# Softmax normalisation of the first attention, with the group-norm steps and the row-max turn rescheduled around it

A Trainium2 kernel in raw Bass, reviewed for correctness before it was run.

## The reference

~~~python
import numpy as np
import jax
import jax.numpy as jnp
def _softmax(x, axis=-1):
    return jax.nn.softmax(x, axis=axis)
def _gelu(x):
    return jax.nn.gelu(x, approximate=True)
def _silu(x):
    return jax.nn.silu(x)
def _sigmoid(x):
    return jax.nn.sigmoid(x)
def _layernorm(x, axis=-1, eps=1e-5):
    m = jnp.mean(x, axis=axis, keepdims=True)
    v = jnp.var(x, axis=axis, keepdims=True)
    return (x - m) / jnp.sqrt(v + eps)
def _scatter_add(tgt, idx, src, axis=0):
    return tgt.at[idx].add(src)
def _segment_sum(src, seg, n):
    return jax.ops.segment_sum(src, seg, n)
kernel_name = 'mk_conv_attn_hybrid_d2_conv_nchw128_4fc5e9'
def setup_inputs(seed: int = 0):
    np.random.seed(seed)
    _w = jnp.asarray
    def _rec_inputs():
        import jax
        import jax.numpy as jnp
        _gk = jax.random.key(seed)
        x = -0.0005207 + 1.001 * jax.random.normal(jax.random.fold_in(_gk, 1), (4, 128, 64, 64), jnp.float32)
        return x
    x = _rec_inputs()
    def _L0_conv_setup():
        import jax, jax.numpy as jnp
        import numpy as np
        def _prelu(x, a):
            return jnp.where(x >= 0, x, a * x)
        def _conv1x1(x, w, b, a):
            y = jnp.einsum('oc,nchw->nohw', w, x) + b[None, :, None, None]
            return _prelu(y, a)
        key = jax.random.key(seed)
        ks = jax.random.split(key, 8)
        N, C, H, W = (4, 128, 64, 64)
        Cr = C // 2
        sC = 1.0 / np.sqrt(C)
        x = jax.random.normal(ks[0], (N, C, H, W), dtype=jnp.float32)
        w1 = jax.random.normal(ks[1], (Cr, C), dtype=jnp.float32) * sC
        b1 = jnp.zeros((Cr,), dtype=jnp.float32)
        a1 = jnp.asarray(0.25, dtype=jnp.float32)
        w2 = jax.random.normal(ks[2], (Cr, C), dtype=jnp.float32) * sC
        b2 = jnp.zeros((Cr,), dtype=jnp.float32)
        a2 = jnp.asarray(0.25, dtype=jnp.float32)
        wa = jax.random.normal(ks[3], (C, C), dtype=jnp.float32) * sC
        ba = jnp.zeros((C,), dtype=jnp.float32)
        aa = jnp.asarray(0.25, dtype=jnp.float32)
        return {'x': x, 'w1': w1, 'b1': b1, 'a1': a1, 'w2': w2, 'b2': b2, 'a2': a2, 'wa': wa, 'ba': ba, 'aa': aa}
    _L0_conv_all = _L0_conv_setup()
    _L0_conv_in = {k: v for k, v in _L0_conv_all.items() if k in ('w1', 'b1', 'a1', 'w2', 'b2', 'a2', 'wa', 'ba', 'aa', )}
    del _L0_conv_all
    def _L1_attn_setup():
        import jax, jax.numpy as jnp
        import numpy as np
        SCALE_DIM = 128
        key = jax.random.key(seed)
        inputs = jax.random.normal(key, (16, 2048, 128), dtype=jnp.float32)
        return {'inputs': inputs}
    _L1_attn_all = _L1_attn_setup()
    _L1_attn_in = {k: v for k, v in _L1_attn_all.items() if k in ()}
    del _L1_attn_all
    def _L1_ffn_setup():
        import jax, jax.numpy as jnp
        import numpy as np
        BN_EPS = 1e-05
        key = jax.random.key(seed)
        k1, k2, k3 = jax.random.split(key, 3)
        B, T, I, H = (64, 2048, 128, 128)
        x = jax.random.normal(k1, (B, T, I), dtype=jnp.float32)
        W = jax.random.normal(k2, (H, I), dtype=jnp.float32) * (1.0 / np.sqrt(I))
        V = jnp.linalg.qr(jax.random.normal(k3, (H, H), dtype=jnp.float32))[0]
        gamma = jnp.ones((H,), dtype=jnp.float32)
        beta = jnp.zeros((H,), dtype=jnp.float32)
        return {'x': x, 'W': W, 'V': V, 'gamma': gamma, 'beta': beta}
    _L1_ffn_all = _L1_ffn_setup()
    _L1_ffn_in = {k: v for k, v in _L1_ffn_all.items() if k in ('W', 'V', 'gamma', 'beta', )}
    del _L1_ffn_all
    return {
        "x": x,
        "L0_conv_w1": _L0_conv_in["w1"],
        "L0_conv_b1": _L0_conv_in["b1"],
        "L0_conv_a1": _L0_conv_in["a1"],
        "L0_conv_w2": _L0_conv_in["w2"],
        "L0_conv_b2": _L0_conv_in["b2"],
        "L0_conv_a2": _L0_conv_in["a2"],
        "L0_conv_wa": _L0_conv_in["wa"],
        "L0_conv_ba": _L0_conv_in["ba"],
        "L0_conv_aa": _L0_conv_in["aa"],
        "L1_ffn_W": _L1_ffn_in["W"],
        "L1_ffn_V": _L1_ffn_in["V"],
        "L1_ffn_gamma": _L1_ffn_in["gamma"],
        "L1_ffn_beta": _L1_ffn_in["beta"],
    }
def reference(x, L0_conv_w1, L0_conv_b1, L0_conv_a1, L0_conv_w2, L0_conv_b2, L0_conv_a2, L0_conv_wa, L0_conv_ba, L0_conv_aa, L1_ffn_W, L1_ffn_V, L1_ffn_gamma, L1_ffn_beta):
    import jax
    import jax.numpy as jnp
    def _L0_conv_ref(x, w1, b1, a1, w2, b2, a2, wa, ba, aa):
        import jax, jax.numpy as jnp
        import numpy as np
        def _prelu(x, a):
            return jnp.where(x >= 0, x, a * x)
        def _conv1x1(x, w, b, a):
            y = jnp.einsum('oc,nchw->nohw', w, x) + b[None, :, None, None]
            return _prelu(y, a)
        N, C, H, W = x.shape
        HW = H * W
        e1 = _conv1x1(x, w1, b1, a1).reshape(N, -1, HW)
        e2 = _conv1x1(x, w2, b2, a2).reshape(N, -1, HW)
        asm = _conv1x1(x, wa, ba, aa).reshape(N, C, HW)
        score = jnp.einsum('nci,ncj->nij', e1, e2)
        score = jax.nn.softmax(score, axis=2)
        out = jnp.einsum('nij,ncj->nci', score, asm)
        return out.reshape(N, C, H, W)
    def _L1_attn_ref(inputs):
        import jax, jax.numpy as jnp
        import numpy as np
        SCALE_DIM = 128
        scores = jnp.einsum('bsd,btd->bst', inputs, inputs) / jnp.sqrt(jnp.asarray(inputs.shape[-1], inputs.dtype))
        att = jax.nn.softmax(scores, axis=-1)
        return jnp.einsum('bst,btd->bsd', att, inputs)
    def _L1_ffn_ref(x, W, V, gamma, beta):
        import jax, jax.numpy as jnp
        import numpy as np
        BN_EPS = 1e-05
        B, T, H = (x.shape[0], x.shape[1], W.shape[0])
        Wx = jnp.einsum('bti,hi->bth', x, W)
        flat = Wx.reshape(B * T, H)
        mean = jnp.mean(flat, axis=0)
        var = jnp.var(flat, axis=0)
        Wx = ((flat - mean) * jax.lax.rsqrt(var + BN_EPS) * gamma + beta).reshape(B, T, H)
        Vt = V.T
        def step(yt, wx_t):
            yt = jax.nn.sigmoid(wx_t + yt @ Vt)
            return (yt, yt)
        y0 = jnp.zeros((B, H), dtype=Wx.dtype)
        _, ys = jax.lax.scan(step, y0, jnp.swapaxes(Wx, 0, 1))
        return jnp.swapaxes(ys, 0, 1)
    def _gn(v, G=32, eps=1e-5):
        B_, C_, H_, W_ = v.shape
        g = v.reshape(B_, G, C_ // G, H_, W_)
        m = jnp.mean(g, axis=(2, 3, 4), keepdims=True)
        s = jnp.var(g, axis=(2, 3, 4), keepdims=True)
        return ((g - m) / jnp.sqrt(s + eps)).reshape(v.shape)
    def _ln_c(v, eps=1e-6):
        m = jnp.mean(v, axis=1, keepdims=True)
        s = jnp.var(v, axis=1, keepdims=True)
        return (v - m) / jnp.sqrt(s + eps)
    def _ln_t(v, eps=1e-5):
        m = jnp.mean(v, axis=-1, keepdims=True)
        s = jnp.var(v, axis=-1, keepdims=True)
        return (v - m) / jnp.sqrt(s + eps)
    def _to_tokens(v):
        B_, C_, H_, W_ = v.shape
        return v.reshape(B_, C_, H_ * W_).transpose(0, 2, 1)
    def _from_tokens(t, like):
        B_, C_, H_, W_ = like.shape
        return t.transpose(0, 2, 1).reshape(B_, C_, H_, W_)
    x = x + _L0_conv_ref(_gn(x), L0_conv_w1, L0_conv_b1, L0_conv_a1, L0_conv_w2, L0_conv_b2, L0_conv_a2, L0_conv_wa, L0_conv_ba, L0_conv_aa)
    t = _to_tokens(x)
    t = t + _L1_attn_ref(_ln_t(t))
    t = t + _L1_ffn_ref(_ln_t(t), L1_ffn_W, L1_ffn_V, L1_ffn_gamma, L1_ffn_beta)
    x = _from_tokens(t, x)
    return x
_drawn_inputs = setup_inputs
def setup_inputs(seed=0):
    import zlib
    import numpy as np
    out = dict(_drawn_inputs(seed))
    spreads = {'L0_conv_b1': (0.0, 0.1),
     'L0_conv_b2': (0.0, 0.1),
     'L0_conv_ba': (0.0, 0.1),
     'L1_ffn_gamma': (1.0, 0.6),
     'L1_ffn_beta': (0.0, 0.8)}
    factors = {}
    for name, (base, spread) in spreads.items():
        noise = np.random.default_rng([zlib.crc32(name.encode()), seed]).standard_normal(out[name].shape)
        drawn = base * np.exp(spread * noise) if base else spread * noise
        out[name] = jnp.asarray(drawn.astype(out[name].dtype))
    for name, factor in factors.items():
        out[name] = (out[name] * factor).astype(out[name].dtype)
    return out
~~~

## The kernel before

This version passed the check below.

Parts that the change does not touch are left out, as marked.

~~~python
import concourse.bass as bass
from concourse import mybir
from contextlib import ExitStack
from math import log
F32 = mybir.dt.float32
F16 = mybir.dt.float16
I32 = mybir.dt.int32
ACT = mybir.ActivationFunctionType
ALU = mybir.AluOpType
AX = mybir.AxisListType
def hybrid_kernel(nc, x, w1, b1, a1, w2, b2, a2, wa, ba, aa, W, V, gamma, beta, out):
    B, C, T = x.shape
    CH = w1.shape[0]
    BLK = 512
    NB = T // BLK
    NP = T // 256
    GROUP = C // 32
    HALF = BLK // 2
    LIFT = 6.0 * log(2.0)
    MROW = 64.0
    ROWMAX = float(C) ** 0.5
    LEN = 32
    CHUNKS = T // LEN
    WARM = 12
    COLS = B * CHUNKS
    NG = 2
    GC = COLS // NG
    GB = B // NG
    CLOSE = 2.0 ** -18
    assert C == 128 and CH == 64 and T == 4096 and B == 4 and COLS == 512
    with ExitStack() as ctx:
        def sb(name, shape, dt=F32):
            return ctx.enter_context(nc.sbuf_tensor(name, shape, dt))
        def signal(name):
            return ctx.enter_context(nc.semaphore(name))
        X = sb("X", [C, B * T])
        REG = sb("REG", [C, 32768])
        def f32(at, n):
            return REG[:, at:at + n]
        def f16(at, n):
            return REG[:, at:at + n // 2].bitcast(F16)
        SET = 12288
        key_a = [f16(s * SET, T) for s in range(2)]
# ... lines 44 to 52 left out
        WORK = 2 * SET
# ... lines 54 to 61 left out
        WX_SLOT = [1, 3, 0, 2]
# ... lines 63 to 69 left out
        group_mean = sb("group_mean", [C, C])
        scratch = sb("scratch", [C, 4, BLK])
        ones = sb("ones", [C, C])
        zero = sb("zero", [C, 1])
        ba_row = sb("ba_row", [1, C])
# ... lines 75 to 82 left out
        gn_w = sb("gn_w", [C, 5])
        w_s = scratch[:, 1, 0:3 * C].rearrange("p (j c) -> p j c", c=C)
        bias_s = sb("bias_s", [C, 4])
        ba_s = scratch[0:1, 1, 3 * C:4 * C]
        lane_st = sb("lane_st", [C, 16, 6])
        lane_mv = sb("lane_mv", [C, 16, 2])
        lane_w = sb("lane_w", [C, 3, 16])
        bn_st = sb("bn_st", [C, B * NB, 6])
        bn_mv = sb("bn_mv", [C, 10])
        part_max = scratch[:, 3, 0:16]
        tile_max = scratch[:, 3, 16:20]
        m_hi = scratch[0:4, 3, 64:128].bitcast(F16)
        m_lo = scratch[0:4, 3, 128:192].bitcast(F16)
        lane_bank = (7, 6, 0, 1)
        lane_x = [scratch[:, 0, :], scratch[:, 1, :], f32(WORK, BLK), f32(WORK + 512, BLK)]
        lane_t = [scratch[:, 2, :], scratch[:, 3, :], f32(WORK + 1024, BLK), f32(WORK + 1536, BLK)]
        y_began = scratch[:, 0, :]
        z_buf = scratch[:, 1, :]
        gap = sb("gap", [C, 4])
        flag = sb("flag", [1, 1], I32)
        PS = ctx.enter_context(nc.psum_tensor("PS", [C, 8 * BLK], F32))
        def bank(j, n=1):
            return PS[:, j * BLK:(j + n) * BLK]
        o_bank, mx_bank, small_bank = bank(4), bank(5, 2), bank(7)
        proj_bank = [bank(j) for j in (0, 1, 2, 3, 5, 6)]
        x_loaded = [signal(f"x_loaded{b}") for b in range(B)]
# ... lines 109 to 117 left out
        gn_counted = signal("gn_counted")
        gn_scaled = signal("gn_scaled")
        gn_shift = signal("gn_shift")
        gn_done = signal("gn_done")
        proj_done = signal("proj_done")
        relu_done = signal("relu_done")
# ... lines 124 to 134 left out
        m_hi_made = signal("m_hi_made")
        m_ready = signal("m_ready")
        m_moved = signal("m_moved")
        scores_ready = signal("scores_ready")
        hi_ready = signal("hi_ready")
        full_ready = signal("full_ready")
        lo_ready = signal("lo_ready")
        pv_done = signal("pv_done")
        sum_added = signal("sum_added")
        o_copied = signal("o_copied")
        sums_folded = signal("sums_folded")
        sums_ready = signal("sums_ready")
        inv_made = signal("inv_made")
        o_normed = signal("o_normed")
        x_updated = signal("x_updated")
        lanes = range(4)
        lane_staged = [signal(f"lane_staged{l}") for l in range(2)]
        lane_turned = [signal(f"lane_turned{l}") for l in lanes]
        lane_step = [signal(f"lane_step{l}") for l in lanes]
        lane_normed = [signal(f"lane_normed{l}") for l in lanes]
        lane_back = [signal(f"lane_back{l}") for l in lanes]
        lane_copied = [signal(f"lane_copied{l}") for l in lanes]
# ... lines 157 to 179 left out
        GUESS = float(0x5f3759df)
        RSQRT = 12
        STEPS = RSQRT + 2
# ... lines 183 to 189 left out
        LAST = [[(l, B - 1, (B * NB, (B - 1) * NB, 0, 0)[l] + r, 4 * r + l) for l in lanes] for r in range(NB // 4)]
        LEAD = 24
        PAUSE = NB - 2
# ... lines 193 to 199 left out
        def wx_cols(b, q):
            return bass.ds(WX_SLOT[b] * T + q * BLK, BLK)
        def before(m, ib):
            return (m, ib - 1) if not isinstance(ib, int) or ib else (m - 1, NB - 1)
        SEQ = CHUNKS - 1
# ... lines 205 to 211 left out
        def _(sp):
# ... lines 213 to 228 left out
            for b in range(B):
                with sp.Fori(0, NB) as ib:
                    for row, part in ((CH, m_hi), (CH + 1, m_lo)):
                        if row == CH:
                            sp.wait_ge(m_ready, b * NB + ib + 1)
                        sp.dma_start(query_b[b % 2][row:row + 1, blk(ib)].rearrange("o (t p) -> o t p", p=128),
                                     part).then_inc(m_moved, 16)
            for b in range(B):
                sp.wait_ge(out_ready, b + 1)
                sp.dma_start(out[b], X[:, b * T:(b + 1) * T]).then_inc(stored, 16)
            sp.wait_ge(stored, 16 * B)
        W_LOADS = 16 * (8 + 3 + 3 + 3)
        @block.tensor
        def _(pe):
            pe.sem_inc(proj_done, 1)
# ... lines 244 to 246 left out
            for j in range(5):
                last = nc.tensor.transpose(PS[:, j * C:(j + 1) * C], w_in[:, j, :], ident[:, :])
            last.then_inc(w_turned, 1)
            nc.tensor.matmul(small_bank[:, 0:3], ones[0:1, :], a_row[0:1, 0:3], start=True, stop=True) \
                .then_inc(w_turned, 1)
            pe.wait_ge(w_ready, 1)
            pe.wait_ge(alpha_ready, 1)
            def gn_group(b):
                if b:
                    pe.wait_ge(o_normed, (b - 1) * NB + 1)
                pe.wait_ge(gn_sums, b + 1)
                nc.tensor.matmul(small_bank[:, 0:2], group_mean[:, :], gn_ms[:, :], start=True, stop=True) \
                    .then_inc(gn_mean, 1)
            def gn_biases(b):
                if b:
                    pe.wait_ge(m_ready, (b - 1) * NB + 2)
                pe.wait_ge(gn_scaled, b + 1)
                shift = gn_w[:, 3:4]
                nc.tensor.matmul(small_bank[:, 0:1], w1_t, shift, start=True, stop=True)
                nc.tensor.matmul(small_bank[:, 1:2], w2_t, shift, start=True, stop=True)
                nc.tensor.matmul(small_bank[0:1, 128:256], shift, wa_t, start=True, stop=True).then_inc(gn_shift, 1)
            def prepare(b):
                pe.wait_ge(gn_done, b + 1)
                if b:
                    done = ((b - 1) * NB + PAUSE) * 16
                    pe.wait_ge(full_ready, done + 1)
                    pe.wait_ge(mx_read, done + LEAD)
                for q in range(NB):
                    h, x_q = q % 2, X[:, b * T + q * BLK:b * T + (q + 1) * BLK]
                    pe.wait_ge(relu_done, b * NB + q)
                    nc.tensor.matmul(proj_bank[3 * h], w_s[:, 0, :], x_q, start=True, stop=True) \
                        .then_inc(proj_done, 1)
                    nc.tensor.matmul(proj_bank[3 * h + 1], w_s[:, 1, :], x_q, start=True, stop=True) \
                        .then_inc(proj_done, 1)
                    for t in range(4):
                        o = proj_bank[3 * h + 2][:, t * C:(t + 1) * C]
                        nc.tensor.matmul(o, x_q[:, t * 128:(t + 1) * 128], w_s[:, 2, :], start=True, stop=False)
                        last = nc.tensor.matmul(o, ones[0:1, :], ba_s, start=False, stop=True)
                    last.then_inc(proj_done, 1)
                pe.wait_ge(query_split, (b + 1) * NB + 2)
                pe.wait_ge(value_split, (b + 1) * NB + 2)
            def max_scores(b, ib, p):
                v = b * 128 + ib * 16 + p
                pe.wait_ge(mx_read, v)
                for t in range(2):
                    last = nc.tensor.matmul(mx_bank[:, t * BLK:(t + 1) * BLK],
                                            query_a[b % 2][:, bass.ds(ib * BLK + p // 4 * 128, 128)],
                                            key_a[b % 2][:, (p % 4 * 2 + t) * BLK:(p % 4 * 2 + t + 1) * BLK],
                                            start=True, stop=True)
                last.then_inc(mx_ready, 1)
            def turn_max(g):
                pe.wait_ge(max_found, g + 1)
                nc.tensor.transpose(small_bank[0:4, 0:128], tile_max, ident[:, :]).then_inc(max_turned, 1)
            def products(m):
                s = m % 2
# ... lines 302 to 317 left out
            def weigh(m, ib, p):
# ... lines 319 to 321 left out
                if p == 0:
                    pe.wait_ge(o_copied, m * NB + ib)
                for v in (v_hi, v_lo):
                    for t in range(2):
                        j = 2 * p + t
                        nc.tensor.matmul(o_bank, v[:, j * 128:(j + 1) * 128], p_hi[p % 4][:, t * BLK:(t + 1) * BLK],
                                         start=(p == 0 and t == 0 and v is v_hi), stop=False)
                pe.wait_ge(lo_ready, n + 2)
                for t in range(2):
                    j = 2 * p + t
                    last = nc.tensor.matmul(o_bank, v_hi[:, j * 128:(j + 1) * 128],
                                            p_lo[p % 2][:, t * BLK:(t + 1) * BLK],
                                            start=False, stop=(p == NP - 1 and t == 1))
                last.then_inc(pv_done, 1)
            def column_sums(m, ib, others=()):
                nb = m * NB + ib
                pe.wait_ge(sums_folded, nb + 1)
                pe.wait_ge(o_normed, nb + 1)
                for sem, events in others:
                    pe.wait_ge(sem, events)
                nc.tensor.matmul(small_bank, ones[:, :], sum_end, start=True, stop=True).then_inc(sums_ready, 1)
            def lane_turn(l, x_q, j, staged):
                if staged:
                    pe.wait_ge(lane_staged[l], j + 1)
                pe.wait_ge(lane_stored[l], j)
                for t in range(4):
                    last = nc.tensor.transpose(bank(lane_bank[l])[:, t * 128:(t + 1) * 128],
                                               x_q[:, t * 128:(t + 1) * 128], ident[:, :])
                last.then_inc(lane_turned[l], 1)
            def lane_return(l, j):
                pe.wait_ge(lane_normed[l], j + 1)
                for t in range(4):
                    last = nc.tensor.transpose(bank(lane_bank[l])[:, t * 128:(t + 1) * 128],
                                               lane_t[l][:, t * 128:(t + 1) * 128], ident[:, :])
                last.then_inc(lane_back[l], 1)
            def lane_product(l, kind, b, q, j):
                if kind == "tokens":
                    pe.wait_ge(t_lo_ready, j + 1)
                    turned = bank(lane_bank[l]).bitcast(F16)
                    for part, src in enumerate((t_hi, t_lo)):
                        for t in range(4):
                            last = nc.tensor.transpose(turned[:, part * BLK + t * 128:part * BLK + (t + 1) * 128],
                                                       src[b % 2][:, bass.ds(q * BLK + t * 128, 128)],
                                                       ident16[:, :])
                else:
                    pe.wait_ge(lane_copied[l], ffn_job(l, j) + 1)
                    last = nc.tensor.matmul(bank(lane_bank[l]), W_t, lane_x[l], start=True, stop=True)
                last.then_inc(lane_done[l], 1)
            def attend(m, follows):
                def body(ib):
                    has_before = follows or not isinstance(ib, int) or ib > 0
                    resumes = m + 1 < B and isinstance(ib, int) and ib == PAUSE
                    pm, pb = before(m, ib)
                    nb = m * NB + ib
                    chained = m < B - 1 or m == B - 1 and not (isinstance(ib, int) and ib == NB - 1)
                    others = []
                    if m < B - 1 and not (isinstance(ib, int) and ib == 0):
                        others.append((gn_done, m + 2))
                    for l, kind, b, j0 in jobs(m):
                        if kind == "tokens":
                            others.append((lane_normed[l], j0 + ib + 1))
                    for p in range(NP):
                        scores(m, ib, p)
                        unit = max_unit(m, ib, p)
                        if unit:
                            max_scores(*unit)
                        if p >= 2:
                            weigh(m, ib, p - 2)
                        elif has_before and not resumes:
                            weigh(pm, pb, NP + p - 2)
                        if has_before:
                            if p == 6:
                                column_sums(pm, pb, others)
                        norms_next = m + 1 < B and isinstance(ib, int) and ib == 0
                        if p == 9 and norms_next:
                            gn_group(m + 1)
                        if p == 11 and chained:
                            pe.wait_ge(o_normed, nb + 1)
                            if norms_next:
                                pe.wait_ge(gn_scaled, m + 2)
                            turn_max(nb + 1)
                        for l, kind, b, j0 in jobs(m):
                            j = j0 + ib
                            if p == 2 + 6 * l:
                                lane_turn(l, lane_x[l], j, True)
                            if p == 12 and kind == "ffn":
                                lane_return(l, j)
                            if p == (13 if kind == "tokens" else 14):
                                if kind == "tokens":
                                    pe.wait_ge(o_normed, nb + 1)
                                    if chained:
                                        pe.wait_ge(m_ready, nb + 2)
                                lane_product(l, kind, b, ib, j)
                        if p == 14 and norms_next:
                            gn_biases(m + 1)
                body(0)
                if m < B:
                    with pe.Fori(1, PAUSE) as ib:
                        body(ib)
                    if m + 1 < B:
                        weigh(m, PAUSE - 1, NP - 2)
                        weigh(m, PAUSE - 1, NP - 1)
                        prepare(m + 1)
                    body(PAUSE)
                    body(PAUSE + 1)
                else:
                    with pe.Fori(1, NB) as ib:
                        body(ib)
            def finish(m):
                weigh(m, NB - 1, NP - 2)
                weigh(m, NB - 1, NP - 1)
                column_sums(m, NB - 1)
            gn_group(0)
            gn_biases(0)
            prepare(0)
            for v in range(LEAD):
                max_scores(0, v // 16, v % 16)
                if v == 17:
                    turn_max(0)
            for m in range(2 * B):
                if m >= B:
                    pe.wait_ge(lane_stored[0], (m - B + 1) * NB)
                attend(m, follows=m > 0)
            finish(2 * B - 1)
            pe.wait_ge(x_updated, 2 * B * NB)
            for batch_jobs in LAST:
                for l, b, j, q in batch_jobs:
# ... lines 449 to 463 left out
            pe.wait_ge(gap_ready, 1)
            nc.tensor.transpose(small_bank[0:1, 0:128], gap[:, 0:1], ident[:, :]).then_inc(gap_max, 1)
            pe.wait_ge(flag_ready, 1)
            far = pe.value_load(flag[0:1, 0:1], min_val=0, max_val=1)
            DONE = WARM + LEN
# ... lines 469 to 476 left out
        def _(act):
# ... lines 478 to 485 left out
            def prepare(b):
                s = b % 2
                act.wait_ge(gn_done, b + 1)
                if b:
                    done = ((b - 1) * NB + PAUSE) * 16
# ... lines 491 to 529 left out
            def copy_out(m, ib):
                nb = m * NB + ib
                act.wait_ge(pv_done, (nb + 1) * 16 + 3)
                act.wait_ge(o_normed, nb + 1)
                nc.scalar.activation(o_copy, o_bank, ACT.Copy).then_inc(o_copied, 1)
            def attend(m, follows):
                scale = 1.0 if m < B else C ** -0.5
# ... lines 537 to 590 left out
            DONE = WARM + LEN
# ... lines 592 to 598 left out
        def _(dve):
# ... lines 600 to 605 left out
            def link(ins):
                ins.then_inc(dve_step, 1)
                steps[0] += 1
                dve.wait_ge(dve_step, steps[0])
            def rsqrt(src, v, y, w, after_each, guess=True, rounds=3):
                if guess:
                    after_each(nc.vector.tensor_scalar(v, src, 1e-5, None, ALU.add))
# ... lines 613 to 616 left out
                for _ in range(rounds):
# ... lines 618 to 620 left out
                    after_each(nc.vector.scalar_tensor_tensor(out=y, in0=w, scalar=1.5, in1=y, op0=ALU.add,
                                                              op1=ALU.mult))
            def gn_count(b, q):
                nc.vector.bn_stats(gn_st[:, q, :], X[:, b * T + q * BLK:b * T + (q + 1) * BLK]).then_inc(gn_counted, 1)
            def gn_channels(b):
# ... lines 626 to 628 left out
                nc.vector.tensor_copy(gn_ms[:, 0:1], mean)
                link(nc.vector.tensor_tensor(gn_w[:, 2:3], mean, mean, ALU.mult))
                nc.vector.tensor_tensor(gn_ms[:, 1:2], var, gn_w[:, 2:3], ALU.add).then_inc(gn_sums, 1)
            def gn_scale(b):
                dve.wait_ge(gn_mean, b + 1)
                link(nc.vector.tensor_copy(gn_ms[:, :], small_bank[:, 0:2]))
                link(nc.vector.tensor_tensor(gn_w[:, 2:3], gn_ms[:, 0:1], gn_ms[:, 0:1], ALU.mult))
                link(nc.vector.tensor_tensor(gn_w[:, 0:1], gn_ms[:, 1:2], gn_w[:, 2:3], ALU.subtract))
                rsqrt(gn_w[:, 0:1], gn_w[:, 0:1], gn_w[:, 1:2], gn_w[:, 2:3], link)
                nc.vector.tensor_scalar(w_s[:, :, :].rearrange("p j c -> p (j c)"),
                                        w_t[:, 0:3, :].rearrange("p j c -> p (j c)"), gn_w[:, 1:2], None, ALU.mult)
                nc.vector.scalar_tensor_tensor(out=gn_w[:, 3:4], in0=gn_ms[:, 0:1], scalar=-1.0, in1=gn_w[:, 1:2],
                                               op0=ALU.mult, op1=ALU.mult).then_inc(gn_scaled, 1)
            def gn_bias(b):
                dve.wait_ge(gn_shift, b + 1)
                link(nc.vector.tensor_tensor(bias_s[:, 0:2], bias12[:, :], small_bank[:, 0:2], ALU.add))
                nc.vector.tensor_scalar(bias_s[:, 2:4], bias_s[:, 0:2], -1.0, None, ALU.mult)
                nc.vector.tensor_tensor(ba_s, ba_row[0:1, :], small_bank[0:1, 128:256], ALU.add) \
                    .then_inc(gn_done, 1)
            def prepare(b):
                s = b % 2
                if b:
                    done = ((b - 1) * NB + PAUSE) * 16
                    dve.wait_ge(sum_added, done + 1)
                    dve.wait_ge(lo_ready, done + 1)
                with dve.Fori(0, NB // 2) as i:
                    for h in range(2):
                        n = b * NB + 2 * i + h
                        q = blk(2 * i + h)
                        dve.wait_ge(relu_done, n + 2)
                        for j in range(3):
                            last = nc.vector.scalar_tensor_tensor(out=pos[h][j], in0=neg[j], scalar=neg_a[:, j:j + 1],
                                                                  in1=pos[h][j], op0=ALU.mult, op1=ALU.add)
                        last.then_inc(act_done, 1)
                        dve.wait_ge(act_done, n + 2)
# ... lines 664 to 667 left out
                        dve.wait_ge(key_copied, n + 1)
                        nc.vector.tensor_tensor(key_a[s][CH:C, q], key[CH:C, :], hi_tmp[CH:C, :], ALU.subtract) \
                            .then_inc(key_split, 1)
                    for h in range(2):
# ... lines 672 to 674 left out
                        nc.vector.tensor_tensor(query_b[s][0:CH, q], pos[h][0][0:CH, :], query_a[s][0:CH, q],
                                                ALU.subtract).then_inc(query_split, 1)
            def reduce_max(b, ib, p):
                v = b * 128 + ib * 16 + p
# ... lines 679 to 687 left out
            def split_max(g):
                dve.wait_ge(max_turned, g + 1)
                dve.wait_ge(m_moved, 32 * g)
                turned = small_bank[0:4, 0:128]
                nc.vector.tensor_scalar(m_hi, turned, -1.0 / MROW, None, ALU.mult).then_inc(m_hi_made, 1)
                dve.wait_ge(m_hi_made, g + 1)
                nc.vector.scalar_tensor_tensor(out=m_lo, in0=turned, scalar=-1.0 / MROW, in1=m_hi,
                                               op0=ALU.mult, op1=ALU.subtract).then_inc(m_ready, 1)
            dve.wait_ge(x_loaded[0], 16)
            for q in range(NB):
                gn_count(0, q)
            gn_channels(0)
            dve.wait_ge(w_ready, 1)
            gn_scale(0)
            gn_bias(0)
            dve.wait_ge(alpha_ready, 1)
            def invert(m, ib, half):
                nb = m * NB + ib
                hs = slice(half * HALF, (half + 1) * HALF)
                dve.wait_ge(sums_ready, nb + 1)
                dve.wait_ge(x_updated, nb)
                nc.vector.reciprocal(o_norm[:, hs], small_bank[:, hs]).then_inc(inv_made, 1)
            def normalise(m, ib):
                nb = m * NB + ib
                dve.wait_ge(inv_made, 2 * nb + 2)
                dve.wait_ge(o_copied, nb + 1)
                nc.vector.tensor_tensor(o_norm, o_norm, o_copy, ALU.mult).then_inc(o_normed, 1)
            def lane_stats(l, j, done):
                dve.wait_ge(lane_turned[l], j + 1)
                for t in range(4):
                    last = nc.vector.bn_stats(lane_st[:, 4 * l + t, :], bank(lane_bank[l])[:, t * 128:(t + 1) * 128])
                last.then_inc(lane_step[l], 1)
                dve.wait_ge(lane_step[l], done + 1)
                nc.vector.tensor_copy(lane_w[:, 2, 4 * l:4 * l + 4], lane_st[:, 4 * l:4 * l + 4, 1])
# ... lines 722 to 724 left out
                dve.wait_ge(lane_step[l], done + 2)
            def lane_rsqrt(l, j, part):
                done = [2 + 6 * part]
                def after_each(ins):
                    ins.then_inc(lane_step[l], 1)
# ... lines 730 to 732 left out
                rsqrt(lane_mv[:, mine, 1], lane_w[:, 0, mine], lane_w[:, 1, mine], lane_w[:, 2, mine], after_each,
                      guess=part == 0, rounds=1 + part)
                assert done[0] == (8, STEPS)[part]
            def lane_norm(l, j):
                for t in range(4):
# ... lines 738 to 741 left out
            def lane_lo(l, b, q, j):
                dve.wait_ge(t_hi_ready, j + 1)
                nc.vector.tensor_tensor(t_lo[b % 2][:, blk(q)], lane_t[l], t_hi[b % 2][:, blk(q)], ALU.subtract) \
                    .then_inc(t_lo_ready, 1)
            def lane_count(l, b, q, j):
                dve.wait_ge(lane_stored[l], j + 1)
                nc.vector.bn_stats(bn_st[:, bass.ds(b * NB + q, 1), :], wx[:, wx_cols(b, q)]).then_inc(wx_counted, 1)
            def attend(m, follows):
                def body(ib):
                    has_before = follows or not isinstance(ib, int) or ib > 0
                    chained = m < B - 1 or m == B - 1 and not (isinstance(ib, int) and ib == NB - 1)
                    norms_next = m + 1 < B and isinstance(ib, int) and ib == 0
                    for p in range(NP):
                        n = m * 128 + ib * 16 + p
                        unit = max_unit(m, ib, p)
                        if unit:
                            reduce_max(*unit)
                        if p == 7 and chained:
                            find_max(m * NB + ib + 1)
                        dve.wait_ge(full_ready, n + 2)
                        dve.wait_ge(pv_done, n + 2)
                        nc.vector.tensor_tensor(p_lo[p % 2], p_full[p % 2], p_hi[p % 4], ALU.subtract) \
                            .then_inc(lo_ready, 1)
                        if has_before:
                            if p in (6, 7):
                                invert(*before(m, ib), p - 6)
                            if p == 8:
                                normalise(*before(m, ib))
                        for l, kind, b, j0 in jobs(m):
                            j = j0 + ib
                            if p == 2 + 6 * l:
                                lane_stats(l, j, j * STEPS)
                            if p == 3 + 6 * l:
                                lane_rsqrt(l, j, 0)
                            if p == 4 + 6 * l:
                                lane_rsqrt(l, j, 1)
                            if p == 5 + 6 * l:
                                lane_norm(l, j)
                            if p == 9 and kind == "tokens":
                                lane_lo(l, b, ib, j)
                            if p == 15 and kind == "ffn":
                                lane_count(l, b, ib, j)
                        if p == 12 and chained:
                            split_max(m * NB + ib + 1)
                        if norms_next:
                            if p == 0:
                                dve.wait_ge(x_loaded[m + 1], 16)
                            if p < NB:
                                gn_count(m + 1, p)
                            if p == NB:
                                gn_channels(m + 1)
                            if p == NB + 1:
                                gn_scale(m + 1)
                            if p == 14:
                                gn_bias(m + 1)
                body(0)
                if m < B:
                    with dve.Fori(1, PAUSE) as ib:
                        body(ib)
                    if m + 1 < B:
                        prepare(m + 1)
                    body(PAUSE)
                    body(PAUSE + 1)
                else:
                    with dve.Fori(1, NB) as ib:
                        body(ib)
            def finish(m):
                invert(m, NB - 1, 0)
                invert(m, NB - 1, 1)
                normalise(m, NB - 1)
            prepare(0)
            for v in range(LEAD):
                if v == 16:
                    find_max(0)
                reduce_max(0, v // 16, v % 16)
                if v == 17:
                    split_max(0)
            for m in range(2 * B):
                attend(m, follows=m > 0)
# ... lines 821 to 832 left out
            rsqrt(bn_mv[:, 1:2], bn_mv[:, 7:8], bn_mv[:, 3:4], bn_mv[:, 8:9], link)
            link(nc.vector.tensor_tensor(bn_mv[:, 4:5], bn_mv[:, 3:4], gb[:, 0:1], ALU.mult))
            link(nc.vector.tensor_tensor(bn_mv[:, 6:7], bn_mv[:, 0:1], bn_mv[:, 4:5], ALU.mult))
            nc.vector.tensor_tensor(bn_mv[:, 5:6], gb[:, 1:2], bn_mv[:, 6:7], ALU.subtract).then_inc(bn_ready, 1)
            dve.wait_ge(bn_ready, 1)
            gain = bn_mv[:, 4:5]
# ... lines 839 to 842 left out
            for s in range(WARM + LEN):
                for g in range(NG):
                    src, skip = batch_cols(g, s)
                    z = z_buf[:, g * GC + skip:(g + 1) * GC]
                    if s == 0:
                        if g == 0:
                            link(nc.vector.memset(z_buf, 0.0))
                        nc.vector.tensor_scalar(z, src, gain, None, ALU.mult).then_inc(z_ready[g], 1)
                    else:
                        dve.wait_ge(vy_ready[g], s)
# ... lines 853 to 876 left out
            DONE = WARM + LEN
            with dve.If(far > 0):
                with dve.Fori(0, SEQ) as k:
                    for s in range(LEN):
                        dve.wait_ge(vy_ready[0], DONE - 1 + k * LEN + s + 1)
                        src = wx_steps[:, :, s].rearrange("p (b k) -> p b k", b=B)[:, :, bass.ds(k + 1, 1)]
                        nc.vector.scalar_tensor_tensor(
                            out=z_buf[:, 0:B].rearrange("p (b o) -> p b o", o=1), in0=src, scalar=gain,
                            in1=bank(0)[:, 0:B].rearrange("p (b o) -> p b o", o=1),
                            op0=ALU.mult, op1=ALU.add).then_inc(z_ready[0], 1)
                dve.wait_ge(y_ready[0], DONE + SEQ * LEN)
            for b in range(B):
# ... lines 889 to 893 left out
        def _(pool):
# ... lines 895 to 914 left out
            link(nc.gpsimd.affine_select(out=gm, in_=gm, compare_op=ALU.is_ge, fill=0.0, base=GROUP - 1,
                                         pattern=[[GROUP, C // GROUP], [0, GROUP]], channel_multiplier=-1))
            nc.gpsimd.tensor_copy(ident16[:, :], ident[:, :]).then_inc(consts_set, 1)
            def zeros(rows, n):
                return zero[0:rows, 0:1].broadcast_to([rows, n])
# ... lines 920 to 932 left out
            def stage(l, b, q, j):
                pool.wait_ge(x_updated, ((B if l else 0) + b) * NB + q + 1)
                pool.wait_ge(lane_done[l], j)
                nc.gpsimd.tensor_tensor(lane_x[l], X[:, cols(b, q)], zeros(C, BLK), ALU.add).then_inc(lane_staged[l], 1)
            def update(m, ib):
                nb = m * NB + ib
                pool.wait_ge(o_normed, nb + 2)
                x_b = X[:, cols(m % B, ib)]
                nc.gpsimd.tensor_tensor(x_b, x_b, o_norm, ALU.add).then_inc(x_updated, 1)
            def attend(m, follows):
                def body(ib):
                    has_before = follows or not isinstance(ib, int) or ib > 0
                    for l, kind, b, j0 in jobs(m):
                        stage(l, b, ib, j0 + ib)
                    for p in range(NP):
                        nb = m * NB + ib
                        n = nb * 16 + p
                        full = p_full[p % 2]
                        pool.wait_ge(full_ready, n + 2)
                        pool.wait_ge(sum_added, n + 1)
                        if p == 0:
                            pool.wait_ge(sums_folded, nb)
                        if p == 0:
                            last = nc.gpsimd.tensor_tensor(sum_run, full, zeros(C, 1024), ALU.add)
                        else:
                            last = nc.gpsimd.tensor_tensor(sum_run, sum_run, full, ALU.add)
                        last.then_inc(sum_added, 1)
                        if p == NP - 1:
                            pool.wait_ge(sum_added, n + 2)
                            pool.wait_ge(sums_ready, nb)
                            nc.gpsimd.tensor_tensor(sum_end, sum_run[:, 0:BLK], sum_run[:, BLK:2 * BLK], ALU.add) \
                                .then_inc(sums_folded, 1)
                        if p == 9 and has_before:
                            update(*before(m, ib))
                body(0)
                if m < B:
                    with pool.Fori(1, PAUSE) as ib:
                        body(ib)
                    if m + 1 < B:
                        prepare(m + 1)
                    body(PAUSE)
                    body(PAUSE + 1)
                else:
                    with pool.Fori(1, NB) as ib:
                        body(ib)
# ... lines 978 to 981 left out
_INS = ['x', 'L0_conv_w1', 'L0_conv_b1', 'L0_conv_a1', 'L0_conv_w2', 'L0_conv_b2', 'L0_conv_a2', 'L0_conv_wa',
        'L0_conv_ba', 'L0_conv_aa', 'L1_ffn_W', 'L1_ffn_V', 'L1_ffn_gamma', 'L1_ffn_beta']
def kernel(**inputs):
# ... lines 985 to 992 left out
    for name in _INS:
# ... lines 994 to 999 left out
        args.append(nc.dram_tensor(f"in_{name}", a.shape, _mybir.dt.from_np(a.dtype), kind="ExternalInput").ap())
    args.append(nc.dram_tensor("out_0", (n, c, h * w), _mybir.dt.float32, kind="ExternalOutput").ap())
# ... lines 1002 to 1005 left out
~~~

## The change

In the convolution attention (`m < B`), the replicated column-sum matmul and the 512-wide reciprocal give way to a compact path. The sums land as a [128, 4] block and are inverted there, then turned to [4, 128] and split into two fp16 parts scaled by 2^16. Short one-hot fp16 matmuls spread the parts back over all partitions, and one vector instruction combines scaling and weighting. To make room in the shared small PSUM bank, the group-norm matmuls, the row-max turn and split, and the residual update move to later slots, and the bias step moves into `prepare`. The second attention keeps the old two-half reciprocal.

~~~diff
--- before.py
+++ after.py
@@ -16,8 +16,9 @@
     NP = T // 256
     GROUP = C // 32
     HALF = BLK // 2
     LIFT = 6.0 * log(2.0)
+    INV = 2.0 ** 16
     MROW = 64.0
     ROWMAX = float(C) ** 0.5
     LEN = 32
     CHUNKS = T // LEN
@@ -92,8 +93,11 @@
         part_max = scratch[:, 3, 0:16]
         tile_max = scratch[:, 3, 16:20]
         m_hi = scratch[0:4, 3, 64:128].bitcast(F16)
         m_lo = scratch[0:4, 3, 128:192].bitcast(F16)
+        inv_sum = scratch[:, 3, 20:24]
+        inv_hi = scratch[0:4, 3, 192:256].bitcast(F16)
+        inv_lo = scratch[0:4, 3, 256:320].bitcast(F16)
         lane_bank = (7, 6, 0, 1)
         lane_x = [scratch[:, 0, :], scratch[:, 1, :], f32(WORK, BLK), f32(WORK + 512, BLK)]
         lane_t = [scratch[:, 2, :], scratch[:, 3, :], f32(WORK + 1024, BLK), f32(WORK + 1536, BLK)]
         y_began = scratch[:, 0, :]
@@ -143,8 +147,13 @@
         sum_added = signal("sum_added")
         o_copied = signal("o_copied")
         sums_folded = signal("sums_folded")
         sums_ready = signal("sums_ready")
+        inv_ready = signal("inv_ready")
+        inv_turned = signal("inv_turned")
+        inv_hi_made = signal("inv_hi_made")
+        inv_split = signal("inv_split")
+        inv_spread = signal("inv_spread")
         inv_made = signal("inv_made")
         o_normed = signal("o_normed")
         x_updated = signal("x_updated")
         lanes = range(4)
@@ -252,21 +261,22 @@
             pe.wait_ge(w_ready, 1)
             pe.wait_ge(alpha_ready, 1)
             def gn_group(b):
                 if b:
-                    pe.wait_ge(o_normed, (b - 1) * NB + 1)
+                    pe.wait_ge(m_ready, (b - 1) * NB + 2)
                 pe.wait_ge(gn_sums, b + 1)
                 nc.tensor.matmul(small_bank[:, 0:2], group_mean[:, :], gn_ms[:, :], start=True, stop=True) \
                     .then_inc(gn_mean, 1)
             def gn_biases(b):
                 if b:
-                    pe.wait_ge(m_ready, (b - 1) * NB + 2)
+                    pe.wait_ge(m_ready, (b - 1) * NB + PAUSE + 1)
                 pe.wait_ge(gn_scaled, b + 1)
                 shift = gn_w[:, 3:4]
                 nc.tensor.matmul(small_bank[:, 0:1], w1_t, shift, start=True, stop=True)
                 nc.tensor.matmul(small_bank[:, 1:2], w2_t, shift, start=True, stop=True)
                 nc.tensor.matmul(small_bank[0:1, 128:256], shift, wa_t, start=True, stop=True).then_inc(gn_shift, 1)
             def prepare(b):
+                gn_biases(b)
                 pe.wait_ge(gn_done, b + 1)
                 if b:
                     done = ((b - 1) * NB + PAUSE) * 16
                     pe.wait_ge(full_ready, done + 1)
@@ -338,9 +348,26 @@
                 pe.wait_ge(sums_folded, nb + 1)
                 pe.wait_ge(o_normed, nb + 1)
                 for sem, events in others:
                     pe.wait_ge(sem, events)
-                nc.tensor.matmul(small_bank, ones[:, :], sum_end, start=True, stop=True).then_inc(sums_ready, 1)
+                if m < B:
+                    for t in range(4):
+                        last = nc.tensor.matmul(small_bank[:, t:t + 1], sum_end[:, t * 128:(t + 1) * 128],
+                                                ones[:, 0:1], start=True, stop=True)
+                else:
+                    last = nc.tensor.matmul(small_bank, ones[:, :], sum_end, start=True, stop=True)
+                last.then_inc(sums_ready, 1)
+            def turn_inverse(m, ib):
+                pe.wait_ge(inv_ready, m * NB + ib + 1)
+                nc.tensor.transpose(small_bank[0:4, 0:128], inv_sum, ident[:, :]).then_inc(inv_turned, 1)
+            def spread_inverse(m, ib):
+                pe.wait_ge(inv_split, m * NB + ib + 1)
+                for t in range(4):
+                    for part in (inv_hi, inv_lo):
+                        last = nc.tensor.matmul(small_bank[:, t * 128:(t + 1) * 128],
+                                                ident16[0:4, t:t + 1].broadcast_to([4, C]), part,
+                                                start=part is inv_hi, stop=part is inv_lo)
+                last.then_inc(inv_spread, 1)
             def lane_turn(l, x_q, j, staged):
                 if staged:
                     pe.wait_ge(lane_staged[l], j + 1)
                 pe.wait_ge(lane_stored[l], j)
@@ -375,9 +402,9 @@
                     nb = m * NB + ib
                     chained = m < B - 1 or m == B - 1 and not (isinstance(ib, int) and ib == NB - 1)
                     others = []
                     if m < B - 1 and not (isinstance(ib, int) and ib == 0):
-                        others.append((gn_done, m + 2))
+                        others.append((gn_scaled, m + 2))
                     for l, kind, b, j0 in jobs(m):
                         if kind == "tokens":
                             others.append((lane_normed[l], j0 + ib + 1))
                     for p in range(NP):
@@ -391,15 +418,15 @@
                             weigh(pm, pb, NP + p - 2)
                         if has_before:
                             if p == 6:
                                 column_sums(pm, pb, others)
+                            if p == 8 and pm < B:
+                                turn_inverse(pm, pb)
+                            if p == 10 and pm < B:
+                                spread_inverse(pm, pb)
                         norms_next = m + 1 < B and isinstance(ib, int) and ib == 0
-                        if p == 9 and norms_next:
-                            gn_group(m + 1)
-                        if p == 11 and chained:
+                        if p == 12 and chained:
                             pe.wait_ge(o_normed, nb + 1)
-                            if norms_next:
-                                pe.wait_ge(gn_scaled, m + 2)
                             turn_max(nb + 1)
                         for l, kind, b, j0 in jobs(m):
                             j = j0 + ib
                             if p == 2 + 6 * l:
@@ -411,10 +438,10 @@
                                     pe.wait_ge(o_normed, nb + 1)
                                     if chained:
                                         pe.wait_ge(m_ready, nb + 2)
                                 lane_product(l, kind, b, ib, j)
-                        if p == 14 and norms_next:
-                            gn_biases(m + 1)
+                        if p == NP - 1 and norms_next:
+                            gn_group(m + 1)
                 body(0)
                 if m < B:
                     with pe.Fori(1, PAUSE) as ib:
                         body(ib)
@@ -431,9 +458,8 @@
                 weigh(m, NB - 1, NP - 2)
                 weigh(m, NB - 1, NP - 1)
                 column_sums(m, NB - 1)
             gn_group(0)
-            gn_biases(0)
             prepare(0)
             for v in range(LEAD):
                 max_scores(0, v // 16, v % 16)
                 if v == 17:
@@ -646,8 +672,9 @@
                 nc.vector.tensor_tensor(ba_s, ba_row[0:1, :], small_bank[0:1, 128:256], ALU.add) \
                     .then_inc(gn_done, 1)
             def prepare(b):
                 s = b % 2
+                gn_bias(b)
                 if b:
                     done = ((b - 1) * NB + PAUSE) * 16
                     dve.wait_ge(sum_added, done + 1)
                     dve.wait_ge(lo_ready, done + 1)
@@ -698,19 +725,36 @@
                 gn_count(0, q)
             gn_channels(0)
             dve.wait_ge(w_ready, 1)
             gn_scale(0)
-            gn_bias(0)
             dve.wait_ge(alpha_ready, 1)
-            def invert(m, ib, half):
+            def invert(m, ib):
+                dve.wait_ge(sums_ready, m * NB + ib + 1)
+                nc.vector.reciprocal(inv_sum, small_bank[:, 0:4]).then_inc(inv_ready, 1)
+            def split_inverse(m, ib):
+                nb = m * NB + ib
+                turned = small_bank[0:4, 0:128]
+                dve.wait_ge(inv_turned, nb + 1)
+                nc.vector.tensor_scalar(inv_hi, turned, INV, None, ALU.mult).then_inc(inv_hi_made, 1)
+                dve.wait_ge(inv_hi_made, nb + 1)
+                nc.vector.scalar_tensor_tensor(out=inv_lo, in0=turned, scalar=INV, in1=inv_hi,
+                                               op0=ALU.mult, op1=ALU.subtract).then_inc(inv_split, 1)
+            def normalise(m, ib):
+                nb = m * NB + ib
+                dve.wait_ge(inv_spread, nb + 1)
+                dve.wait_ge(o_copied, nb + 1)
+                dve.wait_ge(x_updated, nb)
+                nc.vector.scalar_tensor_tensor(out=o_norm, in0=small_bank, scalar=1.0 / INV, in1=o_copy,
+                                               op0=ALU.mult, op1=ALU.mult).then_inc(o_normed, 1)
+            def invert_half(m, ib, half):
                 nb = m * NB + ib
                 hs = slice(half * HALF, (half + 1) * HALF)
                 dve.wait_ge(sums_ready, nb + 1)
                 dve.wait_ge(x_updated, nb)
                 nc.vector.reciprocal(o_norm[:, hs], small_bank[:, hs]).then_inc(inv_made, 1)
-            def normalise(m, ib):
+            def weight(m, ib):
                 nb = m * NB + ib
-                dve.wait_ge(inv_made, 2 * nb + 2)
+                dve.wait_ge(inv_made, 2 * (nb - B * NB) + 2)
                 dve.wait_ge(o_copied, nb + 1)
                 nc.vector.tensor_tensor(o_norm, o_norm, o_copy, ALU.mult).then_inc(o_normed, 1)
             def lane_stats(l, j, done):
                 dve.wait_ge(lane_turned[l], j + 1)
@@ -762,12 +806,21 @@
                         dve.wait_ge(pv_done, n + 2)
                         nc.vector.tensor_tensor(p_lo[p % 2], p_full[p % 2], p_hi[p % 4], ALU.subtract) \
                             .then_inc(lo_ready, 1)
                         if has_before:
-                            if p in (6, 7):
-                                invert(*before(m, ib), p - 6)
-                            if p == 8:
-                                normalise(*before(m, ib))
+                            pm, pb = before(m, ib)
+                            if pm < B:
+                                if p == 6:
+                                    invert(pm, pb)
+                                if p == 8:
+                                    split_inverse(pm, pb)
+                                if p == 10:
+                                    normalise(pm, pb)
+                            else:
+                                if p in (6, 7):
+                                    invert_half(pm, pb, p - 6)
+                                if p == 8:
+                                    weight(pm, pb)
                         for l, kind, b, j0 in jobs(m):
                             j = j0 + ib
                             if p == 2 + 6 * l:
                                 lane_stats(l, j, j * STEPS)
@@ -780,21 +833,19 @@
                             if p == 9 and kind == "tokens":
                                 lane_lo(l, b, ib, j)
                             if p == 15 and kind == "ffn":
                                 lane_count(l, b, ib, j)
-                        if p == 12 and chained:
+                        if p == 13 and chained:
                             split_max(m * NB + ib + 1)
                         if norms_next:
-                            if p == 0:
+                            if p == 2:
                                 dve.wait_ge(x_loaded[m + 1], 16)
-                            if p < NB:
-                                gn_count(m + 1, p)
-                            if p == NB:
+                            if 2 <= p < 2 + NB:
+                                gn_count(m + 1, p - 2)
+                            if p == 14:
                                 gn_channels(m + 1)
-                            if p == NB + 1:
+                            if p == NP - 1:
                                 gn_scale(m + 1)
-                            if p == 14:
-                                gn_bias(m + 1)
                 body(0)
                 if m < B:
                     with dve.Fori(1, PAUSE) as ib:
                         body(ib)
@@ -805,11 +856,11 @@
                 else:
                     with dve.Fori(1, NB) as ib:
                         body(ib)
             def finish(m):
-                invert(m, NB - 1, 0)
-                invert(m, NB - 1, 1)
-                normalise(m, NB - 1)
+                invert_half(m, NB - 1, 0)
+                invert_half(m, NB - 1, 1)
+                weight(m, NB - 1)
             prepare(0)
             for v in range(LEAD):
                 if v == 16:
                     find_max(0)
@@ -961,9 +1012,9 @@
                             pool.wait_ge(sum_added, n + 2)
                             pool.wait_ge(sums_ready, nb)
                             nc.gpsimd.tensor_tensor(sum_end, sum_run[:, 0:BLK], sum_run[:, BLK:2 * BLK], ALU.add) \
                                 .then_inc(sums_folded, 1)
-                        if p == 9 and has_before:
+                        if p == 11 and has_before:
                             update(*before(m, ib))
                 body(0)
                 if m < B:
                     with pool.Fori(1, PAUSE) as ib:
~~~

## The check

The check is the build for the chip, then a run in the instruction-level simulator with its race detector on. The run must end, and the outputs must be finite and agree with the reference within bounds. The ways it can end:

A. it passes
B. a data race: two accesses to the same memory (SBUF, PSUM or DRAM) that nothing orders, a PSUM bank conflict among them
C. a semaphore race: a wait that different increments can meet, or an increment or clear that is not ordered with a wait and can change what the wait sees
D. deadlock or hang: instructions wait on each other for ever, whether the build finds the cycle, the simulator stops, or the run times out
E. NaN or inf turns up in an output or on the way
F. wrong values: finite, but they differ from the reference by more than the check allows
G. a read of memory that was never written or still holds another tile's data, or an access out of bounds
H. the build refuses the kernel: no space, an operand or instruction that the hardware rules do not allow, or a check of the builder such as low-precision accumulation
I. the chip stops the program with an error

## The review, before the run

The riskiest resource is bank 7. It is both `small_bank` and lane 0's bank, so every handover has to be closed.

**Inverse chain within one body (PE p=6, 8, 10; DVE p=6, 8, 10).**
- `column_sums` writes columns 0:4, and `invert` reads them after `sums_ready`.
- `turn_inverse` overwrites only after `inv_ready`, and `split_inverse` reads after `inv_turned`.
- `spread_inverse` overwrites after `inv_split`. That covers both DVE reads, because the second read follows `inv_hi_made`.
- `normalise` reads after `inv_spread`. At p=12 `turn_max` waits `o_normed` at `nb + 1`. The update's wait for `nb + 2` implies one initial increment, so this means the previous block is normalised.

**Group norm (m = 0, 1, 2).**
- `gn_group(m+1)` at p=15 waits `m_ready` at `m*NB + 2`. That is the value `split_max(m*NB+1)` leaves at DVE p=13.
- `gn_scale` reads the bank, and the next `column_sums` waits `(gn_scaled, m + 2)`. With `gn_scale(0)` counted, m+2 is exact.
- `gn_biases` in `prepare` waits `m_ready` at `m*NB + PAUSE + 1`, left by the split in body PAUSE-1. PE then waits `gn_done`, so the narrower wait in `others` is enough.
- `link` uses a static count. `gn_bias` calls it before the `Fori` inside `prepare`, so it stays outside any loop.

**Lane 0 tokens.** The `t_hi[b % 2]` double buffer, the `lane_stored[0]` wait before `attend(m)` and the old p=14 `gn_biases` place these jobs at m = 3..6, clear of group norm. `column_sums` waits `lane_normed`. `lane_product` waits `o_normed` and, if chained, `m_ready` at `nb + 2`. At m=4, ib=0 it needs 33, which is 32 normalises plus the initial one.

**Counts.**
- The new path runs for blocks 0..31, the last at m=4, ib=0. The five new semaphores rise once per block from zero, and waits of `nb + 1` match.
- `inv_made` now starts at block 32, and `2 * (nb - B * NB) + 2` fits two increments per block.
- `finish(7)` uses the half path on DVE and the full matmul on PE.

**Deadlock.**
- DVE at slot p needs PE's weigh p-2, which PE issues earlier in slot p.
- `split_max` at 13 needs `turn_max` at 12. The token `lane_product` at PE 13 needs that split, after weigh 11 and scores 13 have been issued.
- `gn_channels` at 14 needs weigh 12, and `gn_scale` at 15 needs weigh 13, which PE issues before `gn_group`.
- Pool's update at 11 follows `normalise` at 10. Pool issues the p=11 sum first, so ACT is not starved.
- ACT's token store is not shown. It would block only if it preceded ACT's own slot-13 exponential.

**SBUF.**
- `inv_sum` 20:24, `inv_hi` 192:256 and `inv_lo` 256:320 are disjoint from the max buffers 0:20 and 64:192.
- They overlap `lane_t[1]`, but lane 1 starts at m=5, after the last use at m=4, ib=0.
- Reuse is safe: `inv_turned` frees `inv_sum`, `inv_spread` frees both halves, and `x_updated` frees `o_norm`.

**Shapes and layout.** `sum_end[:, t*128:...]` as stationary and `ones[:, 0:1]` as moving give query sums on partitions. The transpose makes row t. The one-hot weight, `ident16[0:4, t:t+1].broadcast_to([4, C])`, copies row t to every partition. The step-0 weight pattern is the new construct. The Trainium skill (TensorE) lists column steps from -1,023 to 1,024 for fast weight load, which includes zero.

**PSUM bits.** Each spread group is `start` on hi, then lo on the same columns, finished before the next `start`. The Trainium skill (PSUM) says `first_mm` clears bits and not data, so earlier columns survive. The four single-matmul sums are safe for the same reason.

**Numerics.** With the row maximum removed and `LIFT` giving 64, sums lie between about 2^6 and 2^18. The scaled inverse lies between 2^-2 and about 2^10, inside fp16. The lo part leaves a relative error near 2^-22, and all other products are with 0 or 1.

The least trusted place is the token turn-over of bank 7 at PE p=13, because ACT's side is not shown. The step-0 weight operand comes next.

Chances: A 88%, B 4%, C 1%, D 3%, E 0.5%, F 1.5%, G 0.5%, H 1%, I 0.5%.

Forecast: A.

## The result

The version passed the check.

## Which parts matter

Each of these was run through the same check:

- the change without its part at lines 256 to 269 (from `pe.wait_ge(o_normed, (b - 1) * NB + 1)`) of the kernel before: deadlocked ("DeadlockException: Deadlock detected! / simulate(): machine quiescent with 8 timeline(s) still parked — deadlock: /   core 0 I-12782: parked on SemWait { wait: SyncWait { sync_type: semaphore, id: 115, ant_name: Some("gn_shift"), wait_mode: sem_ge_imm, wait_value: Some(1), wait_reg: None }, receive_overhead_ns: 7 }")
- the change without its part at lines 342 to 401 (from `nc.tensor.matmul(small_bank, ones[:, :], sum_end, start=True, stop=Tru`) of the kernel before: deadlocked ("DeadlockException: Deadlock detected! / simulate(): machine quiescent with 6 timeline(s) still parked — deadlock: /   core 0 I-12802: parked on SemWait { wait: SyncWait { sync_type: semaphore, id: 126, ant_name: Some("mx_ready"), wait_mode: sem_ge_imm, wait_value: Some(35), wait_reg: None }, receive_overhead_ns: 7 }")

## Why

The pass shows that the build, the race detector and the value comparison accepted the version. The places below carried the most risk.

**Bias matmuls and their reader (first left-out run).** The change removes both old PE calls, `gn_biases(0)` and `gn_biases(m + 1)` at p=14, and puts one call at the head of PE's `prepare`. In code order, DVE's `prepare(0)` opens with `gn_bias(0)`, which waits `gn_shift` at 1. PE's `prepare(0)` must issue `gn_biases(0)` before `pe.wait_ge(gn_done, b + 1)`. With the part at 256 to 269 left out, no PE call raises `gn_shift`. DVE waits on it for ever, and PE waits on `gn_done`, which DVE's `gn_bias` would raise. The message names exactly `gn_shift` at 1.

**Place of `gn_group` against its wait (second left-out run).** `gn_group(m + 1)` now waits `m_ready` at `m * NB + 2`, raised by `split_max(m * NB + 1)` after `turn_max(m * NB + 1)`. On PE, `turn_max` is at p=12 and `gn_group` at `p == NP - 1`, so the wait can be met. Leaving out 342 to 401 restores `gn_group` at p=9 and `turn_max` at p=11 but keeps the new wait. PE in its first body then stops at p=9 for an `m_ready` of 2 that its own later `turn_max` must lead to.

The message shows a wait for `mx_ready` at 35. LEAD gives 24 increments, and one unit per slot for p=0 to 9 makes 34, so the missing one is p=10's `max_scores`, just behind the stopped `gn_group`. `max_unit` and the wait in `reduce_max` are left out above, so this count is inferred, though `done + LEAD` in `prepare` agrees with it. That run stops before any block's sums are inverted, so it does not test the inverse chain.

**`others`.** `gn_done` for m+2 now comes only in `prepare(m + 1)`, after the body loop. The change therefore waits `(gn_scaled, m + 2)`, raised by `gn_scale(m + 1)` at DVE p=15 of body 0. Keeping `gn_done` would stop PE at `column_sums` in body 1, ahead of its own `gn_biases` (not run alone).

**Bank 7 through the inverse chain.** Each overwrite waits for the previous reader: `inv_ready` before the transpose, `inv_split` before the spread, and `o_normed` at `nb + 1` before `turn_max`. `inv_split` covers both DVE reads of `turned`, because the second follows `inv_hi_made`. Before `gn_biases`, `m_ready` at `(b - 1) * NB + PAUSE + 1` is the split of body PAUSE-1. The old `+ 2` is met already by the split of body 0, so it would not cover this read. The order would then still follow from the `lo_ready` waits of the two `weigh` calls before `prepare(m + 1)`, among others, which DVE issues after that split if `n` in `weigh` counts as on DVE (not run alone).

**Scratch.** `inv_sum`, `inv_hi` and `inv_lo` lie inside `lane_t[1]`. Lane 1's `stage` waits `x_updated` at least `B * NB + 1` = 33, which needs block 32 updated. The last inverse is for block 31, so the reuse comes later.

**Counts.** `inv_made` now rises only from block 32, and `2 * (nb - B * NB) + 2` allows for it. The old `2 * nb + 2` would ask for 66 at block 32, where only 2 exist (not run).

**Numerics.** If LIFT lifts each row maximum to about 2^6, sums reach at most 2^18. Without INV, an inverse of 2^-18 is an fp16 subnormal with step 2^-24, so relative error could reach about 2^-7. With 2^16 the scaled value is at least 2^-2, and hi plus lo leaves about 2^-22 (not run). The line that uses LIFT is left out above.

The evidence does not settle how much margin the comparison had, nor whether any wait is redundant.

## On a chip

The Trainium skill's TensorE page gives a column-step range for fast weight load that includes 0, but it shows no chip measurement of a step-0 weight like `ident16[0:4, t:t+1].broadcast_to([4, C])`. The skill's PSUM page says a chip gives wrong numbers without an error when one group's start clears another's bits. By the code, each spread group finishes hi and lo before the next start, but no chip run and no timing is shown.

## The review in hindsight

The forecast was right. The deciding steps were the handover-by-handover walk of bank 7 and the deadlock list, which placed `turn_max` at 12, `split_max` at 13 and `gn_group` at 15. It also saw that PE's wait on `gn_done` follows `gn_biases` in `prepare`, the point on which the first left-out run turned.

There are two real gaps, neither of which changed the answer. The review checked the value of `gn_group`'s new wait and, separately, the slots. It never stated that the wait is satisfiable only because `gn_group` comes after `turn_max` on the same engine, and that is what the second left-out run shows.

For the scratch overlap it wrote "lane 1 starts at m=5" with no line behind it. The wait in `stage`, `((B if l else 0) + b) * NB + q + 1`, closes that point from printed code.

## What to carry to other kernels

When a matmul or transpose moves to another slot, check its wait again against its own engine's program order: the event waited for must not depend on something that engine issues later. When a producer moves into another function, find every wait on its semaphore and confirm that a call that is still made raises it to the value waited for, and that this call does not itself come after something held up by that wait. Both left-out runs here deadlocked because edits that belong together were only partly kept: the first lost the new `gn_biases` call while its old calls stayed removed, and the second kept `gn_group`'s new wait but issued it ahead of `turn_max`.
